# A change to a kernel

A Trainium2 kernel in raw Bass. Each change is traced through the code before it is run; then its result is given, and at the end why.

## The inputs

From the reference program:

~~~python
kernel_name = 'mk_seq_postln_d1_jaxref_r4_864b27'
_drawn_inputs = setup_inputs
def setup_inputs(seed: int=0):
    np.random.seed(seed)
    _w = jnp.asarray
    def _L0_attn_setup():
        import jax, jax.numpy as jnp
        import numpy as np
        B, L, DM = (4, 512, 256)
        key = jax.random.key(seed)
        ks = jax.random.split(key, 13)
        n = lambda k, shape, s=1.0: jax.random.normal(k, shape, dtype=jnp.float32) * s
        W_SCALE = 0.02
        K_SCALE = 0.02
        return {'u': n(ks[0], (B, L, DM)), 'Wq': n(ks[1], (DM, DM), W_SCALE), 'bq': n(ks[2], (DM,), W_SCALE), 'Wk': n(ks[3], (DM, DM), W_SCALE), 'bk': n(ks[4], (DM,), W_SCALE), 'Wv': n(ks[5], (DM, DM), W_SCALE), 'bv': n(ks[6], (DM,), W_SCALE), 'k_kernel': n(ks[7], (DM, L), K_SCALE), 'k_D': n(ks[8], (DM,)), 'ssm_kernel': n(ks[9], (DM, L), K_SCALE), 'D': n(ks[10], (DM,)), 'Wo': n(ks[11], (DM, DM), W_SCALE), 'bo': n(ks[12], (DM,), W_SCALE)}
    _L0_attn_in = _L0_attn_setup()
    def _L0_ffn_setup():
        import jax, jax.numpy as jnp
        import numpy as np
        import math
        BETA = 0.9
        THRESHOLD = 1.0
        NUM_STEPS = 5
        ALPHA = 2.0
        @jax.custom_vjp
        def spike_fn(u):
            return (u > 0).astype(u.dtype)
        def _spike_fwd(u):
            return (spike_fn(u), u)
        def _spike_bwd(u, g):
            s = jnp.pi / 2.0 * ALPHA * u
            return (g * (ALPHA / 2.0) / (1.0 + s * s),)
        spike_fn.defvjp(_spike_fwd, _spike_bwd)
        key = jax.random.key(seed)
        k1, k2, k3 = jax.random.split(key, 3)
        n_embd = 256
        x = jax.random.normal(k1, (4, 512, n_embd), dtype=jnp.float32)
        W_fc = jax.random.normal(k2, (4 * n_embd, n_embd), dtype=jnp.float32) / math.sqrt(n_embd)
        W_proj = jax.random.normal(k3, (n_embd, 4 * n_embd), dtype=jnp.float32) / math.sqrt(4 * n_embd)
        return {'x': x, 'W_fc': W_fc, 'W_proj': W_proj}
    _L0_ffn_in = _L0_ffn_setup()
    _d = {'L0_attn_u': _L0_attn_in['u'], 'L0_attn_Wq': _L0_attn_in['Wq'], 'L0_attn_bq': _L0_attn_in['bq'], 'L0_attn_Wk': _L0_attn_in['Wk'], 'L0_attn_bk': _L0_attn_in['bk'], 'L0_attn_Wv': _L0_attn_in['Wv'], 'L0_attn_bv': _L0_attn_in['bv'], 'L0_attn_k_kernel': _L0_attn_in['k_kernel'], 'L0_attn_k_D': _L0_attn_in['k_D'], 'L0_attn_ssm_kernel': _L0_attn_in['ssm_kernel'], 'L0_attn_D': _L0_attn_in['D'], 'L0_attn_Wo': _L0_attn_in['Wo'], 'L0_attn_bo': _L0_attn_in['bo'], 'L0_ffn_W_fc': _L0_ffn_in['W_fc'], 'L0_ffn_W_proj': _L0_ffn_in['W_proj']}
    _x0 = _d['L0_attn_u']
    _d['L0_attn_u'] = jax.random.normal(jax.random.fold_in(jax.random.key(seed), 1), (16, 512, 256), dtype=_x0.dtype)
    del _x0
    return _d
def setup_inputs(seed=0):
    import zlib
    import numpy as np
    out = dict(_drawn_inputs(seed))
    spreads = {}
    factors = {'L0_attn_bq': 8.0,
     'L0_attn_bk': 8.0,
     'L0_attn_bv': 8.0,
     'L0_attn_k_kernel': 5.25,
     'L0_attn_k_D': 2.704,
     'L0_attn_ssm_kernel': 5.227}
    for name, (base, spread) in spreads.items():
        noise = np.random.default_rng([zlib.crc32(name.encode()), seed]).standard_normal(out[name].shape)
        drawn = base * np.exp(spread * noise) if base else spread * noise
        out[name] = jnp.asarray(drawn.astype(out[name].dtype))
    for name, factor in factors.items():
        out[name] = (out[name] * factor).astype(out[name].dtype)
    return out
~~~

## The kernel

This version passes the check below. Parts that the changes do not touch are left out, as marked.

~~~python
from contextlib import ExitStack
import concourse.bass as bass
from concourse import mybir
ALU = mybir.AluOpType
ACT = mybir.ActivationFunctionType
F32 = mybir.dt.float32
F16 = mybir.dt.float16
BF16 = mybir.dt.bfloat16
I32 = mybir.dt.int32
AX = mybir.AxisListType
P = 128
B, L, D, F = 16, 512, 256, 1024
NI = L // P
DT = D // P
FT = F // P
TOK = B * L
COL = NI * B
CH = 32
NC = D // CH
G = 8
GPC = CH // G
NG = D // G
HG = G // 2
HP = P // 2
QP = P // 4
ROWS = P + D * 2 * L
NCOPY = 16
SLICE = G * 2 * L
AHEAD = 8
NKP = 2 * AHEAD
NU = 8
UP = TOK // NU
BOTH = 4
PIECES = 2
EPS = 1e-5
X1S = 2.0 ** 10
cW, cK1, cK2, cF, cP, cH, cLK, cLV, cBK, cBV, cL1 = range(11)
NST = 11
# ... lines 39 to 41 left out
    def spikes(bits):
        y = np.array(bits, np.int32).view(np.float32)
        mem, n = np.float32(0.0), 0
        for _ in range(5):
            reset = one if mem > one else np.float32(0.0)
            mem = np.float32(np.float32(np.float32(beta * mem) + y) - reset)
            n += bool(mem > one)
        return n
# ... lines 50 to 60 left out
def build(nc, uT, u, wcat, wk_n, wv_n, bias, bo, k1, k2, kd1, kd2, woT, wfT, wpT, out):
    theta = spike_thresholds()
    STAIRS = 2 * len(theta)
    w16_dram = nc.dram_tensor("w16_dram", [P, NC, 2, DT * 3 * CH], F16, kind="Internal").ap()
    ksplit_dram = nc.dram_tensor("ksplit_dram", [2, D * 2 * L], F16, kind="Internal").ap()
    kpad_dram = nc.dram_tensor("kpad_dram", [2, NCOPY, ROWS], F16, kind="Internal").ap()
    with ExitStack() as ctx:
        def sb(name, shape, dt):
            return ctx.enter_context(nc.sbuf_tensor(name, shape, dt))
        def sem(name):
            return ctx.enter_context(nc.semaphore(name))
        qy = sb("qy", [P, D * COL], F32)
        ident = sb("ident", [P, P], F32)
        ident16 = sb("ident16", [P, P], BF16)
        part_max = sb("part_max", [P, 16], F32)
        all_max = sb("all_max", [P, 16], F32)
        u_maxima = sb("u_maxima", [P, NU + 2], F32)
        u_max = sb("u_max", [P, 1], F32)
        data_max = sb("data_max", [P, 4], F32)
        w_scale = sb("w_scale", [P, 6], F32)
        w_unscale = sb("w_unscale", [P, 6], F32)
        d_scale = sb("d_scale", [P, 3], F32)
        d_unscale = sb("d_unscale", [P, 3], F32)
        relu_scale = sb("relu_scale", [P, 1], F32)
        scratch = sb("scratch", [P, 16], F32)
        read_factor = sb("read_factor", [P, 8], F32)
        stair_at = sb("stair_at", [P, 8], F32)
        cell = sb("cell", [P, 2], F32)
        eps = sb("eps", [P, NI], F32)
        half_neg = sb("half_neg", [P, NI], F32)
        KB = 256
        arena = sb("arena", [P, 628 * KB // 4], F32)
        at = [0]
        def part(kb, dt, pattern=None, **dims):
            a = arena[:, int(at[0]):int(at[0] + kb * KB)]
            at[0] += kb * KB
            if dt != F32:
                a = a.bitcast(dt)
            return a.rearrange(pattern, **dims) if pattern else a
# ... lines 100 to 111 left out
        T = part(8 * 8, F16, "p (k c a n) -> p k c a n", k=8, c=HG, a=2)
        step_st = k16[:, 0, 0:P]
        at[0] = 0
        w16 = part(6, F16, "p (c a x) -> p c a x", c=NC, a=2)
        at[0] = t_at + 4 * 8 * KB
        k_st = part(8, F32, "p (c t n) -> p c t n", c=2, t=DT)
        ksplit = part(8, F16, "p (c t a n) -> p c t a n", c=2, t=DT, a=2)
        w_st = part(6, F32, "p (c x) -> p c x", c=NC)
        wn_st = part(4, F32, "p (c t n) -> p c t n", c=2, t=DT)
        kd_st = part(0.25, F32)[:, 0:2 * DT].rearrange("p (c t) -> p c t", c=2)
        at[0] = 0
        wf16 = part(8, F16, "p (a t n) -> p a t n", a=2, t=DT)
        wp16 = part(8, F16, "p (a t n) -> p a t n", a=2, t=FT)
        at[0] = 20 * KB
        stage_at = at[0]
        wf_st = part(8, F32, "p (t n) -> p t n", t=DT)
        wp_st = part(8, F32, "p (t n) -> p t n", t=FT)
        at[0] = stage_at
        h_square = part(8, F32, "p (r n) -> p r n", r=4)
        h16 = part(16, F16, "p (a f n) -> p a f n", a=2, f=FT)
        yT = part(4, F32, "p (t n) -> p t n", t=DT)
        wo = part(2, F32, "p (t n) -> p t n", t=DT)
        bo_b = part(1, F32)
        sum1 = part(4, F32, "p (i n) -> p i n", i=NI)
        u_bo = part(8, F32, "p (r i n) -> p r i n", r=2, i=NI)
        y_seq = part(8, F32, "p (r i n) -> p r i n", r=2, i=NI)
        x1 = part(8, F32, "p (r i n) -> p r i n", r=2, i=NI)
        x16 = part(8, F16, "p (r a t n) -> p r a t n", r=2, a=2, t=DT)
        relu_h = part(16, F32, "p (r n) -> p r n", r=FT)
        spike_count = part(2, BF16)
# ... lines 142 to 148 left out
        ps = ctx.enter_context(nc.psum_tensor("ps", [P, 8, 512], F32))
        PA = ps[:, 0:4, :]
        PAS = (PA, ps[:, 4:8, :])
        PC1 = ps[:, 4:6, :]
        PC2 = ps[:, 6:8, :]
        PT = ps[:, 0:2, :]
        PW = ps[:, 2:4, :]
        PN = PW.rearrange("p a (i n) -> p (a i) n", n=D)
        PH = ps[:, 4:6, :]
        PD = ps[:, 6:8, :]
        ld_k, ld_w, ld_b, ld_wf, ld_wp, ld_wo = (sem(n) for n in ("ld_k", "ld_w", "ld_b", "ld_wf", "ld_wp", "ld_wo"))
        ld_u = [sem(f"ld_u{n}") for n in range(NU)]
        id_zero, id_done, part_max_done, all_max_done = (
            sem(n) for n in ("id_zero", "id_done", "part_max_done", "all_max_done"))
        u_maxima_done, u_max_done, scales1, scale_u, scales2 = (
            sem(n) for n in ("u_maxima_done", "u_max_done", "scales1", "scale_u", "scales2"))
        part_max2_done, all_max2_done, scales3 = (sem(n) for n in ("part_max2_done", "all_max2_done", "scales3"))
        vlink = sem("vlink")
        w_scaled, w_hi, w_lo, f_hi, f_lo = (sem(n) for n in ("w_scaled", "w_hi", "w_lo", "f_hi", "f_lo"))
        u_hi, u_lo, u_scaled, u_lo_pool = (sem(n) for n in ("u_hi", "u_lo", "u_scaled", "u_lo_pool"))
        kpad_zero, kpad_hi, kpad_lo, kpad_head, ksplit_out, w16_out = (
            sem(n) for n in ("kpad_zero", "kpad_hi", "kpad_lo", "kpad_head", "ksplit_out", "w16_out"))
        kpad_out = [sem(f"kpad_out{n}") for n in range(NKP)]
        t_in = [sem(f"t_in{n}") for n in range(4)]
        t2_in = [sem(f"t2_in{n}") for n in range(4)]
        t2_zero = sem("t2_zero")
        t_zero, c1_masked, c2_masked, c2_copied = (
            sem(n) for n in ("t_zero", "c1_masked", "c2_masked", "c2_copied"))
        c1_copied = [sem(f"c1_copied{n}") for n in range(2)]
        c1_half, c2_half, c2_widened, causal_done = (
            sem(n) for n in ("c1_half", "c2_half", "c2_widened", "causal_done"))
# ... lines 180 to 189 left out
        moments = [sem(f"moments{n}") for n in range(2)]
        var_eps_ready = [sem(f"var_eps_ready{n}") for n in range(2)]
        x_turned, x_hi, x_lo, up_done, relu_ready = (
            sem(n) for n in ("x_turned", "x_hi", "x_lo", "up_done", "relu_ready"))
        square_ready, h_hi, h_lo, down_done, stair, counts_turned = (
            sem(n) for n in ("square_ready", "h_hi", "h_lo", "down_done", "stair", "counts_turned"))
        stored = [sem(f"stored{n}") for n in range(2)]
        block = ctx.enter_context(nc.Block())
        GC = G * COL
        u_st = qy[:, :].rearrange("p (t n) -> p t n", t=DT)
        y_by_token = qy[:, :].rearrange("p (d i b) -> p i d b", d=D, i=NI)
        POOL_PIECES = (5, 7)
        def quarter_of(a, quarter):
            return a.rearrange("p (m b) -> p m b", b=B)[:, :, 4 * quarter:4 * quarter + 4]
        def dense(a):
            return a.rearrange("p (m b) -> p m b", b=4)
        def group_in(buf, s):
            nth = s % GPC
            return buf[:, :, nth] if s % PAIR < GPC else buf[:, nth]
        def keys_of(s):
            return group_in(kbuf, s).rearrange("p q (m b) -> p q m b", b=4)
        def by_quarter(a):
            return a.rearrange("p (m q b) -> p q m b", q=GPC, b=4)
        def windows1_of(s, half):
            return T[:, s % 2 * 2 + half]
        def windows2_of(s, half):
            return T[:, 4 + s % 2 * 2 + half].rearrange("p (t c) a n -> p t (c a) n", t=2)
        def shifted(windows):
            t = windows.rearrange("p c a n -> p (c a) n")
            return t[HP:P, :, HP:L], t[0:HP, :, 0:L - HP]
        def widened(windows, n):
            return windows[n:2 * n, :, :, n:L], windows[0:n, :, :, 0:L - n]
        PAIR = 2 * GPC
        def phase1(eng, step):
            with eng.Fori(0, NC // 2 - 1) as pair:
                for s in range(PAIR):
                    step(s, pair * PAIR, True)
            last = (NC // 2 - 1) * PAIR
            for s in range(PAIR):
                step(s, last, s < GPC)
        @block.sync
        def _(sp):
            for c, k in enumerate((k1, k2)):
                sp.dma_start(k_st[:, c], k.rearrange("(t p) n -> p t n", p=P)).then_inc(ld_k, 16)
            sp.dma_start(w_st, wcat).then_inc(ld_w, 16)
            for c, w in enumerate((wk_n, wv_n)):
                sp.dma_start(wn_st[:, c], w.rearrange("(t p) n -> p t n", p=P)).then_inc(ld_w, 16)
            for n in range(NU):
                sp.dma_start(u_st[:, :, n * UP:(n + 1) * UP],
                             uT.rearrange("(t p) n -> p t n", p=P)[:, :, n * UP:(n + 1) * UP]).then_inc(ld_u[n], 16)
            def spread(g):
                at, n = g * SLICE, SLICE // 16
                for conv in range(2):
                    src = ksplit_dram[conv, at:at + SLICE].rearrange("(r n) -> r n", n=n)
                    dst = kpad_dram[conv, :, P + at:P + at + SLICE].rearrange("k (r n) -> r k n", n=n)
                    sp.dma_start(dst, src.unsqueeze(1).to_broadcast([16, NCOPY, n])).then_inc(kpad_out[g % NKP], 16)
            def load_windows(conv, half, g):
                row = HG * 2 * L
# ... lines 248 to 256 left out
                else:
                    for n in range(PIECES):
                        sp.dma_start(windows1_of(g, half)[0:HP, n * c:(n + 1) * c].rearrange("p c a n -> p (c a n)"),
                                     bass.AP(first.tensor, first.offset + n * run,
                                             [[ROWS - HP // NCOPY, NCOPY], [-1, HP // NCOPY], [1, run]])
                                     ).then_inc(t_in[g % 2 * 2 + half], 16)
            def load_w(chunk, dst, done):
                sp.dma_start(dst.rearrange("p a t x -> p (a t x)"),
                             w16_dram[:, chunk:chunk + 1].rearrange("p c a x -> p (c a x)")).then_inc(done, 16)
            sp.wait_ge(w16_out, 16)
            load_w(0, wcur, ld_wcur)
# ... lines 268 to 279 left out
            def load_windows2(g, half):
                if g >= 2:
                    sp.wait_ge(c2_half, 2 * (g - 2) + half + 1)
                load_windows(1, half, g)
# ... lines 284 to 305 left out
            def load_u(b, r):
                sp.dma_start(u_bo[:, r], u[bass.ds(b * NI, NI)].rearrange("i p n -> p i n")).then_inc(ld_u_seq[r], 16)
            def store(b, r):
                sp.wait_ge(out_ready, b + 1)
                sp.dma_start(out[bass.ds(b * NI, NI)].rearrange("i p n -> p i n"), out_buf[:, r]).then_inc(stored[r], 16)
            def next_u(b, r):
                sp.wait_ge(sum1_ready, b - 1)
                load_u(b, r)
# ... lines 314 to 329 left out
        def _(act):
            for c, d in enumerate((kd1, kd2)):
                act.dma_start(kd_st[:, c], d.rearrange("(t p) -> p t", p=P),
                              allow_slow_non_contiguous=True).then_inc(ld_k, 16)
            act.dma_start(bias_b.rearrange("p c s d -> p (c s d)"), bias.partition_broadcast(P)).then_inc(ld_b, 16)
            def as_pairs(dst, src):
                return dst.bitcast(F32), src.bitcast(F32)
            act.wait_ge(id_done, 2)
            nc.scalar.activation(*as_pairs(causal, step_st), ACT.Copy).then_inc(causal_done, 1)
            act.wait_ge(scales1, 1)
            nc.scalar.activation(w_st, w_st, ACT.Copy, scale=w_scale[:, cW:cW + 1]).then_inc(w_scaled, 1)
            act.wait_ge(w_scaled, 1)
            nc.scalar.activation(w16[:, :, 0], w_st, ACT.Copy).then_inc(w_hi, 1)
            for c in range(2):
                nc.scalar.activation(k_st[:, c], k_st[:, c], ACT.Copy,
                                     scale=w_scale[:, cK1 + c:cK1 + c + 1]).then_inc(w_scaled, 1)
            for c in range(2):
                act.wait_ge(w_scaled, c + 2)
                nc.scalar.activation(ksplit[:, c, :, 0], k_st[:, c], ACT.Copy).then_inc(kpad_hi, 1)
            act.wait_ge(w_lo, 1)
            act.wait_ge(w_hi, 1)
# ... lines 351 to 366 left out
            def k_part(g):
                act.wait_ge(proj_read, GPC * (g // GPC + 1))
                if g >= 1:
                    act.wait_ge(c1_half, 2 * (g - 1) + 2)
                nc.scalar.activation(by_quarter(k16[:, 0]), keys_of(g), ACT.Copy).then_inc(k_hi, 1)
            def copy_windows(s, g, half):
                act.wait_ge(c1_masked, 2 * g + half + 1)
                nc.scalar.activation(*as_pairs(*shifted(windows1_of(s, half))), ACT.Copy).then_inc(c1_copied[half], 1)
            def copy_windows2(g, half):
                act.wait_ge(c2_widened, 2 * g + half + 1)
                nc.scalar.activation(*as_pairs(*widened(windows2_of(g, half), HP)), ACT.Copy).then_inc(c2_copied, 1)
            def step(s, g):
                act.wait_ge(kv_ready, g + 1)
                nc.scalar.activation(kv16[:, s % 2, 0], kv, ACT.Copy).then_inc(kv_hi, 1)
                if g + 1 < NG:
                    k_part(g + 1)
                if 0 < g < NG - 1:
                    copy_windows(s + 1, g + 1, 0)
                if 0 < g < NG - GPC - 1:
                    copy_windows(s + 1, g + 1, 1)
                for half in range(2):
                    copy_windows2(g, half)
# ... lines 389 to 395 left out
            def y_turn(i):
                act.wait_ge(y_turned, i + 1)
                nc.scalar.activation(yT, PT, ACT.Copy).then_inc(yT_ready, 1)
            def norm(half, i, r):
                src, dst = (sum1, x1[:, r]) if half == 0 else (x2, out_buf[:, r])
                act.wait_ge((shift1_ready, shift2_ready)[half], i + 1)
                for j in range(NI):
                    last = nc.scalar.activation(dst[:, j], src[:, j], ACT.Identity, bias=neg_mean[:, half, j:j + 1],
                                                scale=inv_root[:, half, j:j + 1])
                last.then_inc((x1_ready, out_ready)[half], 1)
            def x_turn(i, r):
                act.wait_ge(x_turned, i + 1)
                nc.scalar.activation(x16[:, r, 0], PT, ACT.Copy, scale=X1S).then_inc(x_hi, 1)
            def hidden_relu(i, f):
                act.wait_ge(up_done, i * FT + f + 1)
                if not isinstance(i, int) or i >= 1:
                    act.wait_ge(square_ready, i * FT + f - FT + 1)
                nc.scalar.activation(relu_h[:, f], PH[:, f % 2], ACT.Relu, scale=read_factor[:, 4:5]).then_inc(relu_ready, 1)
            def hidden_hi(i, f):
                act.wait_ge(square_ready, i * FT + f + 1)
                nc.scalar.activation(h16[:, 0, f], h_square[:, f % 4], ACT.Copy).then_inc(h_hi, 1)
            HI_LAG = 3
# ... lines 418 to 458 left out
        def _(pool):
            nc.gpsimd.memset(ident[:, :], 0.0).then_inc(id_zero, 1)
            nc.gpsimd.memset(zeros, 0.0).then_inc(kpad_zero, 1)
            nc.gpsimd.memset(step_st, 1.0).then_inc(id_zero, 1)
            nc.gpsimd.memset(half_neg[:, :], -0.5).then_inc(id_zero, 1)
            nc.gpsimd.memset(eps[:, :], EPS).then_inc(id_zero, 1)
            pool.wait_ge(id_zero, 4)
            nc.gpsimd.affine_select(out=ident[:, :], in_=ident[:, :], compare_op=ALU.not_equal, fill=1.0,
                                    base=0, pattern=[[-1, P]], channel_multiplier=1).then_inc(id_done, 1)
            nc.gpsimd.affine_select(out=step_st, in_=step_st, compare_op=ALU.is_ge, fill=0.0,
                                    base=0, pattern=[[1, P]], channel_multiplier=-1).then_inc(id_done, 1)
            pool.wait_ge(id_done, 1)
            nc.gpsimd.tensor_copy(ident16[:, :], ident[:, :]).then_inc(id_done, 1)
            pool.wait_ge(part_max_done, 1)
            nc.gpsimd.partition_all_reduce(all_max[:, 0:NST], part_max[:, 0:NST], P, bass.bass_isa.ReduceOp.max
                                           ).then_inc(all_max_done, 1)
            pool.wait_ge(w_hi, 1)
            nc.gpsimd.tensor_tensor(w16[:, :, 1], w_st, w16[:, :, 0], ALU.subtract).then_inc(w_lo, 1)
            for c in range(2):
                pool.wait_ge(kpad_hi, c + 1)
                nc.gpsimd.tensor_tensor(ksplit[:, c, :, 1], k_st[:, c], ksplit[:, c, :, 0], ALU.subtract
                                        ).then_inc(kpad_lo, 1)
            pool.wait_ge(u_maxima_done, 1)
            nc.gpsimd.partition_all_reduce(u_max[:, :], u_maxima[:, NU:NU + 1], P, bass.bass_isa.ReduceOp.max
                                           ).then_inc(u_max_done, 1)
            def k_part(s, g):
                pool.wait_ge(k_hi, g + 1)
                nc.gpsimd.tensor_tensor(by_quarter(k16[:, 1]), keys_of(s), by_quarter(k16[:, 0]),
                                        ALU.subtract).then_inc(k_lo, 1)
            def step(s, base, more):
                pool.wait_ge(kv_hi, base + s + 1)
                nc.gpsimd.tensor_tensor(kv16[:, s % 2, 1], kv, kv16[:, s % 2, 0], ALU.subtract).then_inc(kv_lo, 1)
                if not (isinstance(base, int) and base + s == NG - 1):
                    k_part(s + 1, base + s + 1)
            def split_u(n):
                pool.wait_ge(u_hi, n + 1)
                cols = slice(n * UP, (n + 1) * UP)
                nc.gpsimd.tensor_tensor(u16[:, 1, :, cols], u_st[:, :, cols], u16[:, 0, :, cols], ALU.subtract
                                        ).then_inc(u_lo_pool, 1)
# ... lines 498 to 500 left out
            phase1(pool, step)
            pool.wait_ge(part_max2_done, 1)
            nc.gpsimd.partition_all_reduce(all_max[:, cF:cF + 3], part_max[:, cF:cF + 3], P, bass.bass_isa.ReduceOp.max
                                           ).then_inc(all_max2_done, 1)
            def gather(i, r):
                if not isinstance(i, int) or i >= 2:
                    pool.wait_ge(y_turned, i - 1)
                nc.gpsimd.tensor_copy(y_seq[:, r], y_by_token[:, :, :, bass.ds(i, 1)].rearrange("p i d b -> p i (d b)")
                                      ).then_inc(y_seq_ready, 1)
            def add_bo(i, r, nth):
                pool.wait_ge(ld_u_seq[r], 16 * nth)
                nc.gpsimd.tensor_tensor(u_bo[:, r], u_bo[:, r],
                                        bo_b[:, 0:D].unsqueeze(1).to_broadcast([P, NI, D]), ALU.add
                                        ).then_inc(u_bo_ready, 1)
            def h_part(i, f):
                pool.wait_ge(h_hi, i * FT + f + 1)
                nc.gpsimd.tensor_tensor(h16[:, 1, f], h_square[:, f % 4], h16[:, 0, f], ALU.subtract).then_inc(h_lo, 1)
            def root(half, i):
                pool.wait_ge((moments1_ready, moments2_ready)[half], i + 1)
                nc.gpsimd.tensor_tensor(var_eps[:, half], mean_var[:, half, :, 1], eps[:, :], ALU.add
                                        ).then_inc(var_eps_ready[half], 1)
                pool.wait_ge(var_eps_ready[half], i + 1)
                nc.gpsimd.tensor_tensor(inv_root[:, half], var_eps[:, half], half_neg[:, :], ALU.pow
                                        ).then_inc((root1_ready, root2_ready)[half], 1)
            pool.wait_ge(ld_wo, 32)
            add_bo(0, 0, 1)
            add_bo(1, 1, 1)
            pool.wait_ge(y_ready, NG)
            gather(1, 1)
            gather(2, 0)
            root(0, 0)
            def body(i, r, nth, left, first=False):
                if left:
                    root(0, i + 1)
                for f in range(FT):
                    h_part(i, f)
                if not first:
                    root(1, i - 1)
                if left > 1:
                    add_bo(i + 2, r, nth)
                if left > 2:
                    gather(i + 3, 1 - r)
# ... lines 543 to 551 left out
        def _(pe):
            def project(quarter, n, banks=PA, before=0):
# ... lines 554 to 566 left out
                last.then_inc(proj, 1)
            def convolve(half, out, data, taps, done):
                for c in range(HG):
                    ch = half * HG + c
                    k = 0
                    for delta in range(NI):
                        cols = (NI - delta) * B
                        for tp, xp in ((0, 0), (0, 1), (1, 0)):
                            last = nc.tensor.matmul(out[:, ch * COL + delta * B:(ch + 1) * COL],
                                                    taps(c, tp)[:, delta * P:(delta + 1) * P],
                                                    data[:, xp, ch * COL:ch * COL + cols],
                                                    start=(k == 0), stop=(k == 3 * NI - 1))
                            k += 1
                last.then_inc(done, 1)
            pe.wait_ge(ld_wcur, 16)
            for quarter in range(GPC):
                pieces = (quarter + 1) * NU // GPC
                by_pool = sum(n < pieces for n in POOL_PIECES)
                pe.wait_ge(u_lo, pieces - by_pool)
                if by_pool:
                    pe.wait_ge(u_lo_pool, by_pool)
                project(quarter, quarter, PAS[quarter % 2], 1)
            def conv1(s, g):
                pe.wait_ge(k_lo, g + 1)
                if not isinstance(g, int) or g >= 2:
                    pe.wait_ge(kv_ready, g - 1)
                for half in range(2):
                    pe.wait_ge(c1_copied[half], g + 1)
                    convolve(half, PC1[:, s % 2], k16, lambda c, a: windows1_of(s, half)[:, c, a], c1_half)
            def conv2(s, g):
                pe.wait_ge(kv_lo, g + 1)
                if not isinstance(g, int) or g >= 2:
                    pe.wait_ge(y_ready, g - 1)
                for half in range(2):
                    pe.wait_ge(c2_copied, 2 * g + half + 1)
                    convolve(half, PC2[:, s % 2], kv16[:, s % 2], lambda c, a: windows2_of(s, half)[:, c // 2, c % 2 * 2 + a],
                             c2_half)
            def step(g):
                if g < NG - GPC:
                    if g % GPC == 0:
                        pe.wait_ge(wcur_ready, 2 * (g // GPC + 1))
                    project(g % GPC, g + GPC, PA, int(g == 0))
                if g == 0:
                    pe.wait_ge(proj_read, GPC)
                conv1(g, g)
                if g:
                    conv2(g - 1, g - 1)
            def pair_of_steps(nth):
                g = FIRST + 2 * nth
                with pe.If(nth < (NG - GPC - FIRST) // 2):
                    with pe.If(nth % 2 == 0):
                        pe.wait_ge(wcur_ready, nth + FIRST // 2 + 2)
                        project(0, g + GPC)
                    with pe.Else():
# ... lines 621 to 630 left out
            FIRST = GPC
# ... lines 632 to 635 left out
            conv2(NG - 1, NG - 1)
            def turn(src, done):
                for i in range(NI):
                    for t in range(DT):
                        last = nc.tensor.transpose(PT[:, t, i * P:(i + 1) * P], src[:, i, t * P:(t + 1) * P],
                                                   ident[:, :])
                last.then_inc(done, 1)
            def turn_y(i, r):
                if isinstance(i, int) and i == 0:
                    pe.wait_ge(y_first_ready, 1)
                else:
                    pe.wait_ge(y_seq_ready, i)
                if not isinstance(i, int) or i >= 2:
                    pe.wait_ge(x_lo, i - 1)
                    pe.wait_ge(x_hi, i - 1)
                turn(y_seq[:, r], y_turned)
            def project_out(i):
                pe.wait_ge(yT_ready, i + 1)
                if not isinstance(i, int) or i >= 1:
                    pe.wait_ge(sum1_ready, i)
                if not isinstance(i, int) or i >= 3:
                    pe.wait_ge(sum2_ready, i - 2)
                for j in range(NI):
                    for t in range(DT):
                        last = nc.tensor.matmul(PW[:, j // 2, (j % 2) * D:(j % 2 + 1) * D], yT[:, t, j * P:(j + 1) * P],
                                                wo[:, t], start=(t == 0), stop=(t == DT - 1))
                last.then_inc(wo_done, 1)
            def turn_x(i, r, y_before=True):
                pe.wait_ge(x1_ready, i + 1)
                if y_before:
                    pe.wait_ge(yT_ready, i + 2)
                turn(x1[:, r], x_turned)
# ... lines 668 to 680 left out
            def down_part(t, f, h, w, first, last):
                return nc.tensor.matmul(PD[:, t], wp16[:, w, f, t * P:(t + 1) * P], h16[:, h, f], start=first, stop=last)
# ... lines 683 to 697 left out
            def down_second(part):
                for f in range(BOTH, FT) if part == 0 else range(FT):
                    for h, w in ((0, 0), (0, 1)) if part == 0 else ((1, 0),):
                        last = down_part(1, f, h, w, False, f == FT - 1 and h == 1)
                if part:
                    last.then_inc(down_done, 1)
            def turn_counts(i, left):
                pe.wait_ge(stair, i * STAIRS + STAIRS)
                if left:
                    pe.wait_ge(sum1_ready, i + 3)
                for j in range(NI):
                    for t in range(DT):
                        last = nc.tensor.matmul(PN[:, j, t * P:(t + 1) * P], spike_count[:, t * L + j * P:t * L + (j + 1) * P],
                                                ident16[:, :], start=True, stop=True)
                last.then_inc(counts_turned, 1)
            def body(i, r, left):
# ... lines 714 to 725 left out
                down_second(1)
            pe.wait_ge(id_done, 3)
            turn_y(0, 0)
            pe.wait_ge(ld_wo, 32)
# ... lines 730 to 744 left out
        def _(dve):
            links = [0]
            def link(ins):
                links[0] += 1
                ins.then_inc(vlink, 1)
                dve.wait_ge(vlink, links[0])
            def pow2(dst, inv, src, tmp):
                link(nc.vector.tensor_scalar(tmp, src, 1e-12, None, ALU.max))
                link(nc.vector.tensor_scalar(tmp.bitcast(I32), tmp.bitcast(I32), 0x7F800000, None, ALU.bitwise_and))
                link(nc.vector.tensor_scalar(dst.bitcast(I32), tmp.bitcast(I32), -1.0, float(268 << 23),
                                             ALU.mult, ALU.add))
                link(nc.vector.tensor_scalar(inv.bitcast(I32), dst.bitcast(I32), -1.0, float(254 << 23),
                                             ALU.mult, ALU.add))
            nc.vector.memset(T[HP:P, 0:4].rearrange("p k c a n -> p (k c a) n")[:, :, 0:HP], 0.0).then_inc(t_zero, 1)
            link(nc.vector.memset(part_max[:, :], 0.0))
            dve.wait_ge(ld_k, 64)
            for c in range(2):
                tap0 = k_st[:, c, :, 0:1].rearrange("p t o -> p (t o)")
                link(nc.vector.tensor_tensor(tap0, tap0, kd_st[:, c], ALU.add))
            def max_abs(dst, src, axis=AX.XY):
                link(nc.vector.tensor_reduce(dst, src, axis, ALU.max, apply_absolute_value=True))
            def max_of_row_sums(col, src, n):
                link(nc.vector.tensor_reduce(scratch[:, 0:n], src, AX.X, ALU.add, apply_absolute_value=True))
                max_abs(part_max[:, col:col + 1], scratch[:, 0:n], AX.X)
            for c in range(2):
                max_abs(part_max[:, cK1 + c:cK1 + c + 1], k_st[:, c])
            max_of_row_sums(cL1, k_st[:, 0], DT)
            dve.wait_ge(ld_w, 48)
            max_abs(part_max[:, cW:cW + 1], w_st)
            max_of_row_sums(cLK, wn_st[:, 0], DT)
            max_of_row_sums(cLV, wn_st[:, 1], DT)
            dve.wait_ge(ld_b, 16)
            for col, s in ((cBK, 0), (cBV, 1)):
                max_abs(part_max[:, col:col + 1], bias_b[:, :, s])
            dve.wait_ge(vlink, links[0])
            nc.vector.tensor_copy(part_max[:, NST:NST + 1], part_max[:, 0:1]).then_inc(part_max_done, 1)
            dve.wait_ge(all_max_done, 1)
            pow2(w_scale[:, 0:3], w_unscale[:, 0:3], all_max[:, 0:3], scratch[:, 0:3])
            nc.vector.memset(part_max[:, cF:cF + 3], 0.0).then_inc(scales1, 1)
            for n in range(NU):
                dve.wait_ge(ld_u[n], 16)
                max_abs(u_maxima[:, n:n + 1], u_st[:, :, n * UP:(n + 1) * UP])
            nc.vector.tensor_reduce(u_maxima[:, NU:NU + 1], u_maxima[:, 0:NU], AX.X, ALU.max).then_inc(u_maxima_done, 1)
            dve.wait_ge(u_max_done, 1)
            pow2(d_scale[:, 0:1], d_unscale[:, 0:1], u_max[:, :], scratch[:, 0:1])
            nc.vector.memset(cell[:, 0:1], 0.0).then_inc(scale_u, 1)
            link(nc.vector.tensor_scalar(scratch[:, 0:1], u_max[:, :], all_max[:, cLV:cLV + 1], all_max[:, cBV:cBV + 1],
                                         ALU.mult, ALU.add))
            link(nc.vector.tensor_scalar(data_max[:, 1:2], u_max[:, :], all_max[:, cLK:cLK + 1], all_max[:, cBK:cBK + 1],
                                         ALU.mult, ALU.add))
            link(nc.vector.tensor_scalar(data_max[:, 2:3], data_max[:, 1:2], all_max[:, cL1:cL1 + 1], scratch[:, 0:1],
                                         ALU.mult, ALU.mult))
            pow2(d_scale[:, 1:3], d_unscale[:, 1:3], data_max[:, 1:3], scratch[:, 1:3])
            uw = read_factor[:, 1:2]
            link(nc.vector.tensor_tensor(uw, d_unscale[:, 0:1], w_unscale[:, cW:cW + 1], ALU.mult))
            nc.vector.tensor_tensor(read_factor[:, 0:1], uw, d_scale[:, 1:2], ALU.mult)
            link(nc.vector.tensor_scalar(scratch[:, 0:1], d_scale[:, 2:3], d_unscale[:, 1:2], w_unscale[:, cK1:cK1 + 1], ALU.mult, ALU.mult))
# ... lines 802 to 809 left out
            def split_u(n):
                dve.wait_ge(u_hi, n + 1)
                cols = slice(n * UP, (n + 1) * UP)
                nc.vector.scalar_tensor_tensor(u16[:, 1, :, cols], u_st[:, :, cols], d_scale[:, 0:1], u16[:, 0, :, cols],
                                               ALU.mult, ALU.subtract).then_inc(u_lo, 1)
            def tiles_of(banks, s):
                return banks.rearrange("p i (b x) -> p x (i b)", b=4)[:, s * CH:(s + 1) * CH]
            def bias_of(chunk, s):
                b = bias_b[:, bass.ds(chunk, 1), s].rearrange("p c d -> p (c d)")
                return b.to_broadcast([P, CH, NI * 4])
            def read_scaled(s, buf, quarter, r, chunk, banks):
                src, factor, bias_s = tiles_of(banks, s), read_factor[:, 2 * s:2 * s + 1], bias_of(chunk, s)
                if r == 0:
                    return nc.vector.scalar_tensor_tensor(buf[:, quarter].rearrange("p b (d m) -> p (b d) m", d=G),
                                                          src, factor, bias_s, ALU.mult, ALU.add)
                for n in range(GPC):
                    some = slice(n * G, (n + 1) * G)
                    last = nc.vector.scalar_tensor_tensor(buf[:, n, quarter].rearrange("p (d m) -> p d m", d=G),
                                                          src[:, some], factor, bias_s[:, some], ALU.mult, ALU.add)
                return last
            def read_keys_queries(quarter, r, n, chunk, banks=PA):
                dve.wait_ge(proj, n + 1)
                read_scaled(0, kbuf, quarter, r, chunk, banks)
                dst = quarter_of(qy[:, bass.ds(chunk * CH * COL, CH * COL)], quarter)
                nc.vector.tensor_tensor(dst.rearrange("p (d i) b -> p d i b", i=NI),
                                        tiles_of(banks, 2).rearrange("p d (i b) -> p d i b", b=4),
                                        bias_of(chunk, 2).rearrange("p d (i b) -> p d i b", b=4), ALU.add)
            def read_values(quarter, r, chunk, banks=PA):
                read_scaled(1, vbuf, quarter, r, chunk, banks).then_inc(proj_read, 1)
                if quarter == GPC - 1 and chunk + 1 < NC:
                    dve.wait_ge(ld_wnext, 16 * (chunk + 1))
                    nc.vector.tensor_copy(wcur, wnext).then_inc(wcur_ready, 2)
            def read_projection(quarter, r, n, chunk, banks=PA):
                read_keys_queries(quarter, r, n, chunk, banks)
                read_values(quarter, r, chunk, banks)
            def mask(conv, s, g, half):
                if conv == 0:
                    dve.wait_ge(t_in[s % 2 * 2 + half], 8 * PIECES * (g - s % 2) + 16 * PIECES)
                else:
                    dve.wait_ge(t2_in[s % 2 * 2 + half], 8 * (g - s % 2) + 16)
                if conv:
                    tri, all_taps = windows2_of(g, half)[0:QP, :, :, 0:QP], causal[0:QP, 0:QP]
                    all_taps = all_taps.unsqueeze(1).unsqueeze(1).to_broadcast([QP, 2, HG, QP])
                else:
                    tri = windows1_of(s, half)[0:HP].rearrange("p c a n -> p (c a) n")[:, :, 0:HP]
                    all_taps = causal[0:HP, 0:HP].unsqueeze(1).to_broadcast([HP, 2 * HG, HP])
                nc.vector.tensor_tensor(tri, tri, all_taps, ALU.mult).then_inc((c1_masked, c2_masked)[conv], 1)
            def windows1(s, g):
                for half in range(2):
                    mask(0, s, g, half)
                if isinstance(g, int) and g >= NG - GPC:
                    dve.wait_ge(c1_masked, 2 * g + 2)
                    if g == NG - GPC:
                        dve.wait_ge(c1_copied[1], g)
                    nc.vector.tensor_copy(*shifted(windows1_of(s, 1))).then_inc(c1_copied[1], 1)
            def windows2(g):
                if g == 0:
                    dve.wait_ge(t2_zero, 2)
                def widen(half):
                    dve.wait_ge(c2_masked, 2 * g + half + 1)
                    nc.vector.tensor_copy(*widened(windows2_of(g, half), QP)).then_inc(c2_widened, 1)
                for half in range(2):
                    mask(1, g, g, half)
                for half in range(2):
                    widen(half)
# ... lines 875 to 887 left out
            windows1(1, 1)
            dve.wait_ge(u_lo, NU - len(POOL_PIECES))
            dve.wait_ge(u_lo_pool, len(POOL_PIECES))
            dve.wait_ge(w16_out, 16)
# ... lines 892 to 894 left out
            def times_v(s, g, n):
                dve.wait_ge(c1_half, 2 * g + 2)
                dve.wait_ge(proj_read, n)
                if not isinstance(g, int) or g >= 1:
                    dve.wait_ge(kv_lo, g)
                nc.vector.tensor_tensor(by_quarter(kv), by_quarter(PC1[:, s % 2]),
                                        group_in(vbuf, s).rearrange("p q (m b) -> p q m b", b=4), ALU.mult
                                        ).then_inc(kv_ready, 1)
            def times_q(s, g):
                dve.wait_ge(c2_half, 2 * g + 2)
                q = qy[:, bass.ds(g * GC, GC)]
                nc.vector.scalar_tensor_tensor(q, PC2[:, s % 2], read_factor[:, 3:4], q, ALU.mult, ALU.mult
                                               ).then_inc(y_ready, 1)
# ... lines 908 to 949 left out
            nc.vector.scalar_tensor_tensor(wf16[:, 1], wf_st, w_scale[:, cF:cF + 1], wf16[:, 0],
                                           ALU.mult, ALU.subtract).then_inc(f_lo, 1)
            def norm_factors(half, i, src):
                dve.wait_ge((sum1_ready, sum2_ready)[half], i + 1)
                for j in range(NI):
                    last = nc.vector.bn_stats(bn_parts[:, half, j], src[:, j])
                last.then_inc(moments[half], 1)
                dve.wait_ge(moments[half], i + 1)
                nc.vector.memset(cell[:, half:half + 1], 0.0)
                for j in range(NI):
                    last = nc.vector.bn_aggr(mean_var[:, half, j], bn_parts[:, half, j])
                last.then_inc((moments1_ready, moments2_ready)[half], 1)
            def norm_shift(half, i):
                dve.wait_ge((root1_ready, root2_ready)[half], i + 1)
                nc.vector.scalar_tensor_tensor(neg_mean[:, half], mean_var[:, half, :, 0], -1.0, inv_root[:, half], ALU.mult, ALU.mult
                                               ).then_inc((shift1_ready, shift2_ready)[half], 1)
            def first_sum(i, r):
                dve.wait_ge(wo_done, i + 1)
                dve.wait_ge(u_bo_ready, i + 1)
                if not isinstance(i, int) or i >= 1:
                    dve.wait_ge(x1_ready, i)
                nc.vector.tensor_tensor(sum1.rearrange("p i n -> p (i n)"), PW.rearrange("p a n -> p (a n)"),
                                        u_bo[:, r].rearrange("p i n -> p (i n)"), ALU.add).then_inc(sum1_ready, 1)
                norm_factors(0, i, sum1)
            def split_x(i, r):
                dve.wait_ge(x_hi, i + 1)
                nc.vector.scalar_tensor_tensor(x16[:, r, 1], PT, X1S, x16[:, r, 0], ALU.mult, ALU.subtract
                                               ).then_inc(x_lo, 1)
            def square(i, f):
                dve.wait_ge(relu_ready, i * FT + f + 1)
                if not (isinstance(i, int) and i == 0 and f < 4):
                    dve.wait_ge(h_lo, i * FT + f - 3)
                nc.vector.tensor_tensor(h_square[:, f % 4], relu_h[:, f], relu_h[:, f], ALU.mult).then_inc(square_ready, 1)
            def spikes(i, half, edges):
                dve.wait_ge(down_done, i * 2 + half + 1)
                y, c = PD[:, half], spike_count[:, half * 512:(half + 1) * 512]
                for n in edges:
                    if n == 0:
                        ins = nc.vector.tensor_scalar(c, y, stair_at[:, 0:1], None, ALU.is_gt)
                    else:
                        dve.wait_ge(stair, i * STAIRS + half * len(theta) + n)
                        ins = nc.vector.scalar_tensor_tensor(c, y, stair_at[:, n:n + 1], c, ALU.is_gt, ALU.add)
                    ins.then_inc(stair, 1)
            def second_sum(i, r, first):
                dve.wait_ge(counts_turned, i + 1)
                if not first:
                    dve.wait_ge(out_ready, i)
                nc.vector.scalar_tensor_tensor(x2.rearrange("p i n -> p (i n)"), PN.rearrange("p i n -> p (i n)"), 1.0 / len(theta),
                                               x1[:, r].rearrange("p i n -> p (i n)"), ALU.mult, ALU.add
                                               ).then_inc(sum2_ready, 1)
                norm_factors(1, i, x2)
# ... lines 1001 to 1030 left out
def kernel(**inputs):
# ... lines 1032 to 1046 left out
    ins, args = {}, []
    for name, a in arrays.items():
        ins[f"in_{name}"] = np.ascontiguousarray(a)
        args.append(nc.dram_tensor(f"in_{name}", a.shape, mybir.dt.from_np(a.dtype), kind="ExternalInput").ap())
    args.append(nc.dram_tensor("out", (B * NI, P, D), F32, kind="ExternalOutput").ap())
# ... lines 1052 to 1055 left out
~~~

## The check

Each version is built for the chip and then run in the instruction-level simulator with its race detector on. The run must end, and the outputs must be finite and agree with the reference within bounds. A version can fail by a data race, a semaphore race, a deadlock, NaN or inf, wrong values, a read of memory that it has not written, or a refusal by the build. The simulator fills memory that was never written with NaN and refuses most reads of bytes that still belong to an earlier tile.

## Change 1, to the kernel above

~~~diff
--- before.py
+++ after.py
@@ -76,6 +76,7 @@
         all_max = sb("all_max", [P, 16], F32)
         u_maxima = sb("u_maxima", [P, NU + 2], F32)
         u_max = sb("u_max", [P, 1], F32)
+        row_sums = sb("row_sums", [P, 6], F32)
         data_max = sb("data_max", [P, 4], F32)
         w_scale = sb("w_scale", [P, 6], F32)
         w_unscale = sb("w_unscale", [P, 6], F32)
@@ -122,8 +123,13 @@
         at[0] = 0
         wf16 = part(8, F16, "p (a t n) -> p a t n", a=2, t=DT)
         wp16 = part(8, F16, "p (a t n) -> p a t n", a=2, t=FT)
+        spread_max = part(0.5, F32)
         at[0] = 20 * KB
         stage_at = at[0]
+        at[0] = 32 * KB
+        folded = part(16, F32, "p (k n) -> p k n", k=4)
+        row_junk = part(2, F32)
+        at[0] = stage_at
         wf_st = part(8, F32, "p (t n) -> p t n", t=DT)
         wp_st = part(8, F32, "p (t n) -> p t n", t=FT)
         at[0] = stage_at
@@ -164,6 +170,8 @@
             sem(n) for n in ("u_maxima_done", "u_max_done", "scales1", "scale_u", "scales2"))
         part_max2_done, all_max2_done, scales3 = (sem(n) for n in ("part_max2_done", "all_max2_done", "scales3"))
         vlink = sem("vlink")
+        taps_ready, row_sums_done = (sem(n) for n in ("taps_ready", "row_sums_done"))
+        u_folded, turned0, spread0, max_read = (sem(n) for n in ("u_folded", "turned0", "spread0", "max_read"))
         w_scaled, w_hi, w_lo, f_hi, f_lo = (sem(n) for n in ("w_scaled", "w_hi", "w_lo", "f_hi", "f_lo"))
         u_hi, u_lo, u_scaled, u_lo_pool = (sem(n) for n in ("u_hi", "u_lo", "u_scaled", "u_lo_pool"))
         kpad_zero, kpad_hi, kpad_lo, kpad_head, ksplit_out, w16_out = (
@@ -199,6 +207,7 @@
         u_st = qy[:, :].rearrange("p (t n) -> p t n", t=DT)
         y_by_token = qy[:, :].rearrange("p (d i b) -> p i d b", d=D, i=NI)
         POOL_PIECES = (5, 7)
+        FOLDED = 4
         def quarter_of(a, quarter):
             return a.rearrange("p (m b) -> p m b", b=B)[:, :, 4 * quarter:4 * quarter + 4]
         def dense(a):
@@ -336,6 +345,14 @@
                 return dst.bitcast(F32), src.bitcast(F32)
             act.wait_ge(id_done, 2)
             nc.scalar.activation(*as_pairs(causal, step_st), ACT.Copy).then_inc(causal_done, 1)
+            def add_rows(src, size, n):
+                nc.scalar.activation(row_junk[:, 0:size], src, ACT.Abs, accum_out=row_sums[:, n:n + 1]).then_inc(row_sums_done, 1)
+            act.wait_ge(ld_w, 48)
+            for n in range(2 * DT):
+                add_rows(wn_st[:, n // DT, n % DT], D, DT + n)
+            act.wait_ge(taps_ready, 1)
+            for n in range(DT):
+                add_rows(k_st[:, 0, n], L, n)
             act.wait_ge(scales1, 1)
             nc.scalar.activation(w_st, w_st, ACT.Copy, scale=w_scale[:, cW:cW + 1]).then_inc(w_scaled, 1)
             act.wait_ge(w_scaled, 1)
@@ -469,18 +486,16 @@
                                     base=0, pattern=[[1, P]], channel_multiplier=-1).then_inc(id_done, 1)
             pool.wait_ge(id_done, 1)
             nc.gpsimd.tensor_copy(ident16[:, :], ident[:, :]).then_inc(id_done, 1)
-            pool.wait_ge(part_max_done, 1)
-            nc.gpsimd.partition_all_reduce(all_max[:, 0:NST], part_max[:, 0:NST], P, bass.bass_isa.ReduceOp.max
-                                           ).then_inc(all_max_done, 1)
+            for n in range(FOLDED):
+                pool.wait_ge(ld_u[n], 16)
+                nc.gpsimd.tensor_tensor(folded[:, n], u_st[:, 0, n * UP:(n + 1) * UP], u_st[:, 1, n * UP:(n + 1) * UP],
+                                        ALU.abs_max).then_inc(u_folded, 1)
             pool.wait_ge(w_hi, 1)
             nc.gpsimd.tensor_tensor(w16[:, :, 1], w_st, w16[:, :, 0], ALU.subtract).then_inc(w_lo, 1)
             for c in range(2):
                 pool.wait_ge(kpad_hi, c + 1)
                 nc.gpsimd.tensor_tensor(ksplit[:, c, :, 1], k_st[:, c], ksplit[:, c, :, 0], ALU.subtract
                                         ).then_inc(kpad_lo, 1)
-            pool.wait_ge(u_maxima_done, 1)
-            nc.gpsimd.partition_all_reduce(u_max[:, :], u_maxima[:, NU:NU + 1], P, bass.bass_isa.ReduceOp.max
-                                           ).then_inc(u_max_done, 1)
             def k_part(s, g):
                 pool.wait_ge(k_hi, g + 1)
                 nc.gpsimd.tensor_tensor(by_quarter(k16[:, 1]), keys_of(s), by_quarter(k16[:, 0]),
@@ -578,6 +593,16 @@
                                                     start=(k == 0), stop=(k == 3 * NI - 1))
                             k += 1
                 last.then_inc(done, 1)
+            def cross_max(src, n, nth, ready, done):
+                pe.wait_ge(ready, 1)
+                nc.tensor.transpose(ps[0:n, 6, 0:P], src, ident[:, :]).then_inc(turned0, 1)
+                pe.wait_ge(spread0, nth + 1)
+                nc.tensor.transpose(ps[:, 7, 0:n], spread_max[0:n, :], ident[0:n, 0:n]).then_inc(done, 1)
+            pe.wait_ge(id_done, 3)
+            cross_max(part_max[:, 0:NST], NST, 0, part_max_done, all_max_done)
+            pe.wait_ge(max_read, 1)
+            cross_max(u_maxima[:, NU:NU + 1], 1, 1, u_maxima_done, u_max_done)
+            pe.wait_ge(max_read, 2)
             pe.wait_ge(ld_wcur, 16)
             for quarter in range(GPC):
                 pieces = (quarter + 1) * NU // GPC
@@ -760,32 +785,45 @@
             dve.wait_ge(ld_k, 64)
             for c in range(2):
                 tap0 = k_st[:, c, :, 0:1].rearrange("p t o -> p (t o)")
-                link(nc.vector.tensor_tensor(tap0, tap0, kd_st[:, c], ALU.add))
+                ins = nc.vector.tensor_tensor(tap0, tap0, kd_st[:, c], ALU.add)
+                link(ins)
             def max_abs(dst, src, axis=AX.XY):
                 link(nc.vector.tensor_reduce(dst, src, axis, ALU.max, apply_absolute_value=True))
             def max_of_row_sums(col, src, n):
                 link(nc.vector.tensor_reduce(scratch[:, 0:n], src, AX.X, ALU.add, apply_absolute_value=True))
                 max_abs(part_max[:, col:col + 1], scratch[:, 0:n], AX.X)
+            nc.vector.memset(cell[:, 0:1], 0.0).then_inc(taps_ready, 1)
             for c in range(2):
                 max_abs(part_max[:, cK1 + c:cK1 + c + 1], k_st[:, c])
-            max_of_row_sums(cL1, k_st[:, 0], DT)
             dve.wait_ge(ld_w, 48)
             max_abs(part_max[:, cW:cW + 1], w_st)
-            max_of_row_sums(cLK, wn_st[:, 0], DT)
-            max_of_row_sums(cLV, wn_st[:, 1], DT)
+            dve.wait_ge(row_sums_done, 3 * DT)
+            for n, col in enumerate((cL1, cLK, cLV)):
+                max_abs(part_max[:, col:col + 1], row_sums[:, n * DT:(n + 1) * DT], AX.X)
             dve.wait_ge(ld_b, 16)
             for col, s in ((cBK, 0), (cBV, 1)):
                 max_abs(part_max[:, col:col + 1], bias_b[:, :, s])
             dve.wait_ge(vlink, links[0])
             nc.vector.tensor_copy(part_max[:, NST:NST + 1], part_max[:, 0:1]).then_inc(part_max_done, 1)
-            dve.wait_ge(all_max_done, 1)
+            def cross_max(n, nth, dst, done):
+                dve.wait_ge(turned0, nth + 1)
+                link(nc.vector.tensor_reduce(scratch[0:n, 8:9], ps[0:n, 6, 0:P], AX.X, ALU.max))
+                nc.vector.tensor_copy(spread_max[0:n, :], scratch[0:n, 8:9].to_broadcast([n, P])).then_inc(spread0, 1)
+                dve.wait_ge(done, 1)
+                nc.vector.tensor_copy(dst, ps[:, 7, 0:n]).then_inc(max_read, 1)
+                dve.wait_ge(max_read, nth + 1)
+            cross_max(NST, 0, all_max[:, 0:NST], all_max_done)
             pow2(w_scale[:, 0:3], w_unscale[:, 0:3], all_max[:, 0:3], scratch[:, 0:3])
             nc.vector.memset(part_max[:, cF:cF + 3], 0.0).then_inc(scales1, 1)
             for n in range(NU):
-                dve.wait_ge(ld_u[n], 16)
-                max_abs(u_maxima[:, n:n + 1], u_st[:, :, n * UP:(n + 1) * UP])
+                if n < FOLDED:
+                    dve.wait_ge(u_folded, n + 1)
+                    max_abs(u_maxima[:, n:n + 1], folded[:, n], AX.X)
+                else:
+                    dve.wait_ge(ld_u[n], 16)
+                    max_abs(u_maxima[:, n:n + 1], u_st[:, :, n * UP:(n + 1) * UP])
             nc.vector.tensor_reduce(u_maxima[:, NU:NU + 1], u_maxima[:, 0:NU], AX.X, ALU.max).then_inc(u_maxima_done, 1)
-            dve.wait_ge(u_max_done, 1)
+            cross_max(1, 1, u_max[:, :], u_max_done)
             pow2(d_scale[:, 0:1], d_unscale[:, 0:1], u_max[:, :], scratch[:, 0:1])
             nc.vector.memset(cell[:, 0:1], 0.0).then_inc(scale_u, 1)
             link(nc.vector.tensor_scalar(scratch[:, 0:1], u_max[:, :], all_max[:, cLV:cLV + 1], all_max[:, cBV:cBV + 1],
~~~

### Trace

1. The diff, hunk by hunk.
   - Adds `row_sums` [P,6] F32.
   - Adds the arena views `spread_max` (16 to 16.5 KB), `folded` (32 to 48 KB) and `row_junk` (48 to 50 KB).
   - Adds semaphores `taps_ready`, `row_sums_done`, `u_folded`, `turned0`, `spread0`, `max_read`.
   - Adds `FOLDED = 4`.
   - ACT: six `add_rows` activations with `accum_out`.
   - Pool: two `partition_all_reduce` calls go; four `abs_max` folds come.
   - PE: two `cross_max` calls, in PSUM banks 6 and 7.
   - DVE: row sums come from ACT, the cross-partition maxima from PE, and u pieces 0 to 3 from `folded`.

2. Space. `qy` is 256*64*4 = 65536 bytes and the arena 628*64*4 = 160768, together 226304. The printed small tensors before the change come to about 1200 bytes: `ident` 512, `ident16` 256, the maxima and scales about 400, and `eps` and `half_neg` 32. That gives about 227504 of the 229376 bytes in 224 KiB. `neg_mean`, `mean_var`, `bn_parts` and their like are declared in left-out lines; their used shapes suggest 300 to 400 bytes. `row_sums` adds 24, or 32 if padded. The new arena views end at 50 KB of 157. `at[0] = stage_at` restores the old offset, so `wf_st` and `h_square` do not move.

3. Row sums on ACT. Do the counts and columns agree? `for n in range(2 * DT)` writes columns `DT + n` = 2, 3, 4, 5 from `wn_st[:, 0, 0]`, `[0, 1]`, `[1, 0]`, `[1, 1]`. The tap loop writes columns 0 and 1. DVE reads `row_sums[:, n * DT:(n + 1) * DT]`: 0:2 for `cL1`, 2:4 for `cLK`, 4:6 for `cLV`. The wait is `3 * DT` = 6, the full number of increments. The columns match.

4. Are the inputs ready? `act.wait_ge(ld_w, 48)` covers all three weight DMAs. For the taps, DVE waits for `ld_k` 64 and adds `kd_st` through `link`, which waits for each result; only then does the `cell` memset raise `taps_ready`. ACT sees the updated tap 0. DVE's later `max_abs` over `k_st` only reads. ACT rescales `w_st` and `k_st` in place after `scales1`, which follows DVE's wait on all six sums and its linked maxima. The reads are finished.

5. Accumulator operand. By the Trainium skill's ScalarE activation tables page, the accumulator output adds the fp32 results along the free dimension. `Abs` makes that the row sum of magnitudes, and `[P,1]` is its shape. Nothing initialises `row_sums`; each column is an output written once. `row_junk` receives 512 F32 = 2 KB at most, exactly its size. Nobody reads it, and its six writers sit on one strict-FIFO engine.

6. Pool folds. `UP` is 1024, so each slice is 4 KB and four fill 16 KB. Trip 0 waits `ld_u[0]` 16 and reads `u_st[:, 0, 0:1024]` and `u_st[:, 1, 0:1024]`; trip 3 uses 3072:4096. Each increments `u_folded`, and DVE waits `n + 1`. Both operands are SBUF F32, so Pool's missing PSUM port is no obstacle. Larger magnitude of each pair, then a maximum over 1024 columns, equals the old XY maximum. The Trainium skill does not list which ALU operations Pool's `tensor_tensor` accepts, so `ALU.abs_max` there remains a residual build risk.

7. First `cross_max`, n = 11. The part_max copy raises `part_max_done` after `dve.wait_ge(vlink, links[0])`, and all 16 columns were zeroed first, so columns 3 to 5 hold no NaN. PE has `id_done` 3, which includes `ident`. `transpose(ps[0:11, 6, 0:P], part_max[:, 0:11], ident)` has input [128,11] and output [11,128]. DVE waits `turned0` 1 and reduces to `scratch[0:11, 8:9]` under `link`. It broadcasts into `spread_max[0:11, :]` and raises `spread0` to 1. PE then takes input [11,128] with `ident[0:11, 0:11]`, giving [128,11] in bank 7. Each row holds the eleven maxima, the layout `all_max[:, 0:NST]` needs. All outputs are F32 and each fits a bank.

8. Does any bank meet two engines? PE writes bank 6; DVE reads it after `turned0`. PE writes bank 7 after `spread0`; DVE reads it after `done`. PE starts the second call after `max_read` 1, so both reads have ended. The `PAS[1]` projection, which uses banks 4 to 7, comes after `max_read` 2. No collision remains.

9. Second call, n = 1, nth = 1. Its thresholds are `turned0` 2, `spread0` 2, `max_read` 2, and `u_max_done` 1. Each semaphore has one incrementing engine in the printed code. The old Pool increments of `all_max_done` and `u_max_done` were removed, so a wait cannot be met by the wrong party. The second write to `spread_max` follows `all_max_done`, hence the first PE read. `u_maxima[:, NU:NU + 1]` is signalled by its own reduction, whose inputs were linked.

10. Same-engine reads after writes on DVE. `scratch` column 8 is linked before the broadcast; `dst` is waited through `max_read` before `pow2` reads it. `pow2` uses scratch columns 0 to 2, so column 8 is undisturbed.

11. Can the engines wait in a circle? DVE needs six sums; ACT needs `id_done` 2, the loads and `taps_ready`, none of which needs PE. PE needs `part_max_done` and Pool's `id_done` 3. Pool folds before its wait on `w_hi`, while `w_hi` needs `scales1`, which needs only the first `cross_max`. The second needs `u_folded` 4, already ahead of that Pool wait. SP's `load_w` waits for `w16_out`, whose source follows `scales1`; PE waits for `ld_wcur` only after both cross maxima. No cycle.

12. Removed Pool waits. `w16[:, :, 1]` is still guarded by `w_hi`, and `ksplit` by `kpad_hi`. The later reduce of `all_max[:, cF:cF + 3]` waits for `part_max2_done`. The memset of part_max columns 3 to 5 follows the PE read of them, through `all_max_done`.

13. Arena aliases. Is anything live under 16 to 16.5 and 32 to 50 KB? The first layout is partly left out. `kbuf` and `vbuf` need 8 KB each. T takes 64 KB and is the last buffer declared before `at[0] = 0`; with its end at 157 KB it would start at 93, and the staging views at `t_at + 32` KB clear 50. `u16` needs 64 KB and would then cover 32 to 50. Its first write needs `scale_u`, which follows every DVE read of `folded`. This is inference. Whether `bias_b`, `wcur`, `causal` or `zeros` sits under a new view cannot be settled from printed lines. The printed lines show no collision.

14. Weighing. The handshakes, counts, shapes and banks close. The open points are the unprinted arena offsets and Pool's support for `abs_max`. The riskiest printed access is the reuse of `spread_max` and banks 6 and 7 for the second maximum; `pe.wait_ge(max_read, 1)` and `dve.wait_ge(done, 1)` close it. The forecast is a pass.

Verdict before the run: it passes the check (chance of passing: 80 in 100).

### Result

The version was refused by the build.

~~~text
AssertionError: tensor_tensor on nc.gpsimd: abs_max with in0 dt.float32, in1 dt.float32 and out dt.float32 has no Pool-engine datapath: with a floating-point out the Pool engine runs only pow, or add, subtract and mult on floating-point inputs (neuron-cc: NCC_IBIR766 "the Pool engine only supports pow/add/subtract/mult for float TensorTensor", or NCC_IXCG966 / NCC_IXCG083 when in0 is a 32- or 64-bit integer); use nc.vector.tensor_tensor
  line 1090, in kernel: build(nc, *args)
  line 475, in build: @block.gpsimd
  line 491, in _: nc.gpsimd.tensor_tensor(folded[:, n], u_st[:, 0, n * UP:(n + 1) * UP], u_st[:, 1, n * UP:(n + 1) * UP],
~~~

## Trying a fix

Step 6 named this fault and left it as a residual risk: Pool's `tensor_tensor` with `ALU.abs_max`, F32 in and out, has no datapath. Pow, add, subtract and mult cannot give that fold in one instruction, and on DVE it would add passes. DVE's original reduction must return for pieces 0 to 3.

~~~diff
--- before.py
+++ after.py
@@ -127,6 +127,5 @@
         at[0] = 20 * KB
         stage_at = at[0]
-        at[0] = 32 * KB
-        folded = part(16, F32, "p (k n) -> p k n", k=4)
+        at[0] = 48 * KB
         row_junk = part(2, F32)
         at[0] = stage_at
@@ -172,5 +171,5 @@
         vlink = sem("vlink")
         taps_ready, row_sums_done = (sem(n) for n in ("taps_ready", "row_sums_done"))
-        u_folded, turned0, spread0, max_read = (sem(n) for n in ("u_folded", "turned0", "spread0", "max_read"))
+        turned0, spread0, max_read = (sem(n) for n in ("turned0", "spread0", "max_read"))
         w_scaled, w_hi, w_lo, f_hi, f_lo = (sem(n) for n in ("w_scaled", "w_hi", "w_lo", "f_hi", "f_lo"))
         u_hi, u_lo, u_scaled, u_lo_pool = (sem(n) for n in ("u_hi", "u_lo", "u_scaled", "u_lo_pool"))
@@ -208,5 +207,4 @@
         y_by_token = qy[:, :].rearrange("p (d i b) -> p i d b", d=D, i=NI)
         POOL_PIECES = (5, 7)
-        FOLDED = 4
         def quarter_of(a, quarter):
             return a.rearrange("p (m b) -> p m b", b=B)[:, :, 4 * quarter:4 * quarter + 4]
@@ -487,8 +485,4 @@
             pool.wait_ge(id_done, 1)
             nc.gpsimd.tensor_copy(ident16[:, :], ident[:, :]).then_inc(id_done, 1)
-            for n in range(FOLDED):
-                pool.wait_ge(ld_u[n], 16)
-                nc.gpsimd.tensor_tensor(folded[:, n], u_st[:, 0, n * UP:(n + 1) * UP], u_st[:, 1, n * UP:(n + 1) * UP],
-                                        ALU.abs_max).then_inc(u_folded, 1)
             pool.wait_ge(w_hi, 1)
             nc.gpsimd.tensor_tensor(w16[:, :, 1], w_st, w16[:, :, 0], ALU.subtract).then_inc(w_lo, 1)
@@ -817,10 +811,6 @@
             nc.vector.memset(part_max[:, cF:cF + 3], 0.0).then_inc(scales1, 1)
             for n in range(NU):
-                if n < FOLDED:
-                    dve.wait_ge(u_folded, n + 1)
-                    max_abs(u_maxima[:, n:n + 1], folded[:, n], AX.X)
-                else:
-                    dve.wait_ge(ld_u[n], 16)
-                    max_abs(u_maxima[:, n:n + 1], u_st[:, :, n * UP:(n + 1) * UP])
+                dve.wait_ge(ld_u[n], 16)
+                max_abs(u_maxima[:, n:n + 1], u_st[:, :, n * UP:(n + 1) * UP])
             nc.vector.tensor_reduce(u_maxima[:, NU:NU + 1], u_maxima[:, 0:NU], AX.X, ALU.max).then_inc(u_maxima_done, 1)
             cross_max(1, 1, u_max[:, :], u_max_done)
~~~

No Pool `abs_max` remains, and all eight pieces take the reduction that passed before, each behind its own `ld_u[n]`. The row sums on ACT and the cross-partition maxima on PE stay. `row_junk` keeps its place at 48 to 50 KB. The refusal came before the PE and DVE code was built, so a fault there could still show. The larger risk is a buffer on a left-out line beneath `spread_max` or `row_junk`. Chance of passing: 74 in 100.

The patched version failed with a data race.

~~~text
RaceCondition: Single-core race (core 0)
WRITE(arena) without proper synchronization with prior op WRITE(arena) which is Activation instruction #5, but this WRITE is only synchronized with Activation instructions through #0.
Prior Instruction I-569 : ACT Activation wait:S[ld_w]>=48 out=[dt.float32@arena_set+12288:[[40192, 128], [1, 256]], dt.float32@row_sums_set+2:[[6, 128], [1, 1]]] in=[dt.float32@arena_set+37632:[[40192, 128], [1, 256]], 0, 1, 0] func=ActivationFunctionType.Abs  update:S[row_sums_done]++1
Current Instruction I-570 : ACT Activation out=[dt.float32@arena_set+12288:[[40192, 128], [1, 256]], dt.float32@row_sums_set+3:[[6, 128], [1, 1]]] in=[dt.float32@arena_set+37888:[[40192, 128], [1, 256]], 0, 1, 0] func=ActivationFunctionType.Abs  update:S[row_sums_done]++1
  F
~~~

### A second try, on top of the first

The `abs_max` refusal is gone; a second fault that it hid shows: two ACT writes to `row_junk`. Both outputs start at arena word 12288, byte 49152, which is 48 KB. I-569 writes `row_sums` column 2 + 1 = 3... its printed `row_sums_set+2` is column 2, from `wn_st[:, 0, 0]`; I-570 writes column 3. Both write the same 256 words, and I-570 carries no wait. Step 5 held strict FIFO enough, but the report counts I-570 as synchronised only through instruction #0, not #5. The message is cut after its last F. Change 1's shared `row_junk` in `add_rows` set this off, for all six calls. A repair must order each call after the one before; waiting on `row_sums_done` needs no extra arena bytes, unlike six separate junk rows.

~~~diff
--- before.py
+++ after.py
@@ -344,12 +344,14 @@
             act.wait_ge(id_done, 2)
             nc.scalar.activation(*as_pairs(causal, step_st), ACT.Copy).then_inc(causal_done, 1)
-            def add_rows(src, size, n):
+            def add_rows(src, size, n, before):
+                if before:
+                    act.wait_ge(row_sums_done, before)
                 nc.scalar.activation(row_junk[:, 0:size], src, ACT.Abs, accum_out=row_sums[:, n:n + 1]).then_inc(row_sums_done, 1)
             act.wait_ge(ld_w, 48)
             for n in range(2 * DT):
-                add_rows(wn_st[:, n // DT, n % DT], D, DT + n)
+                add_rows(wn_st[:, n // DT, n % DT], D, DT + n, n)
             act.wait_ge(taps_ready, 1)
             for n in range(DT):
-                add_rows(k_st[:, 0, n], L, n)
+                add_rows(k_st[:, 0, n], L, n, 2 * DT + n)
             act.wait_ge(scales1, 1)
             nc.scalar.activation(w_st, w_st, ACT.Copy, scale=w_scale[:, cW:cW + 1]).then_inc(w_scaled, 1)
~~~

The six calls now wait for 0 to 5 earlier increments, in issue order, so each write to `row_junk` follows the completion of the last. DVE still waits for 6, and each new increment comes after ACT's own smaller wait, so no count is disturbed. The tap calls wait for 4 and 5. What remains is the untested handshake between PE and DVE, and an unprinted buffer under `spread_max` or `row_junk`. Chance of passing: 76 in 100.

The patched version passed the check.

The run confirms that both reported faults are gone, in the simulator and not on a chip. It tests all hunks together. For the check the patch cures the fault: the waits are the missing order. Nothing reads `row_junk`, so the order of its writes decides no output value; the waits give the order that the check asks for. Given up is Pool's fold. The second try's "must order each call" is too strict: separate junk rows need no such order. They take 8 KB and would fit at 32 to 48 KB, if no buffer on a left-out line is live there. In the second cause, "column 2 + 1 = 3..." is wrong: I-569 writes column 2.

## Why change 1 failed

The rule that decides the refusal comes from the builder: a floating-point `tensor_tensor` on Pool has only a short set of arithmetic operations. Before the change this maximum ran on DVE as `tensor_reduce` with `apply_absolute_value=True`, which is legal there.

The second fault has its own rule, from the race detector: two writes of one engine to the same SBUF bytes need a wait that covers the first one's completion, or an explicit drain, between them, even when nothing reads the bytes. Issue order is not counted as completion. Before the change the row sums went through `scratch` under `link`, which waited for each write before the next.

On a chip. The build refuses this version, so no program exists and nothing reaches a chip.

The trace in hindsight. Step 6 stood at the failing line. It checked waits, slices, sizes and memory space, then left `ALU.abs_max` on Pool as "a residual build risk", and step 14 named the reuse of `spread_max` and banks 6 and 7 the riskiest printed access and still forecast a pass. The printed kernel gave a hint: every other printed Pool `tensor_tensor` uses `subtract`, `add` or `pow`, while the printed absolute maxima went through DVE's `tensor_reduce`. That hint is not proof, but it warranted more weight.

Step 5 closed the six writes to `row_junk` because they sit on "one strict-FIFO engine"; that alone is issue order, not completion. The build's refusal hid this from the first run, and the run after the first patch reported it. The handshakes between PE and DVE in steps 7 to 10 held when the version with both patches ran.

Step 2's sums recount correctly (226304, 1200, 227504), but it took 224 KiB as the limit without mentioning that the Trainium skill's SBUF page leaves about 208 KiB after the descriptor scratch; the kernel before change 1 already exceeded that and passed.

To carry over. When a change moves elementwise work to Pool, check the ALU operation together with the input and output dtypes: by this message, a `tensor_tensor` there with a floating-point output is limited to `pow`, or `add`, `subtract` and `mult` on floating-point inputs. A junk output in SBUF that several instructions share is still written memory: order its writers by completion, or give each its own bytes.
